# A change to a kernel

A Trainium2 kernel in raw Bass. Each change is traced through the code before it is run; then its result is given, and at the end why.

## The kernel

This version passes the check below. Parts that the changes do not touch are left out, as marked.

~~~python
import concourse.bass as bass
from concourse import mybir
from contextlib import ExitStack
def adaln_ffn_kernel(nc, head, fold_tail, tokens, gate_proj, mix_rows, language, out):
    F32 = mybir.dt.float32
    F32R = mybir.dt.float32r
    I32 = mybir.dt.int32
    U32 = mybir.dt.uint32
    ALU = mybir.AluOpType
    ACT = mybir.ActivationFunctionType
    AX = mybir.AxisListType
    P = 128
    BANK = 512
# ... lines 14 to 19 stand in the diff
    E1 = 8
    ER1 = gate_proj.shape[2] - E1
    R1 = ER1 // E1
    E2 = 4
    SMALL2 = MCOLS - D
    ER2 = SMALL2 - E2
    R2 = ER2 // E2
    COLS = MCOLS + ER1 + E1
# ... lines 28 to 61 stand in the diff
        ident = sb("ident", [P, P])
        ident_r = sb("ident_r", [P, P], F32R)
        lang_i = sb("lang_i", [P, TILES], I32)
# ... lines 65 to 98 stand in the diff
        ident_zero = sem("ident_zero")
        ident_made = sem("ident_made")
        ident_rounded = sem("ident_rounded")
        mask_zero = sem("mask_zero")
        mask_made = sem("mask_made")
        mask_sign = sem("mask_sign")
        expert_made = sem("expert_made")
        high_made = sem("high_made")
        low_made = sem("low_made")
        gate_high = sem("gate_high")
        gate_split = sem("gate_split")
        mix_high = sem("mix_high")
        mix_masked = sem("mix_masked")
        mix_split = sem("mix_split")
        warm = sem("warm")
        contracted = sem("contracted")
# ... lines 115 to 122 stand in the diff
        u_turned = sem("u_turned")
        ut_high_ready = sem("ut_high_ready")
        ut_low_ready = sem("ut_low_ready")
        y_small_ready = sem("y_small_ready")
        neg_max_ready = sem("neg_max_ready")
        y_exp_ready = sem("y_exp_ready")
# ... lines 129 to 142 stand in the diff
            def into_stage(buf, src, width, part=P):
                sp.dma_start(stage[0:part, buf, 0:width], src).then_inc(staged[buf], 16)
            sp.dma_start(stage[:, 0, FIRST_PART:HEAD_W], head[0, :, FIRST_PART:HEAD_W]).then_inc(first_staged, 16)
            into_stage(0, head[0, :, 0:FIRST_PART], FIRST_PART)
# ... lines 147 to 152 left out
            for q in range(2):
                sp.wait_ge(low_made, HEAD_LOADS + q - 1)
                into_stage(q, fold_tail[q], D)
            sp.wait_ge(gate_split, 1)
            into_stage(2, mix_rows, D, MIX)
# ... lines 158 to 180 stand in the diff
            pool.wait_ge(ident_zero, 1)
            nc.gpsimd.affine_select(out=ident[:, :], in_=ident[:, :], compare_op=ALU.not_equal, fill=1.0,
                                    base=0, pattern=[[-1, P]], channel_multiplier=1).then_inc(ident_made, 1)
            nc.gpsimd.iota(expert_no[:, :], pattern=[[1, E1]], base=0, channel_multiplier=0,
# ... lines 185 to 189 left out
            nc.gpsimd.affine_select(out=mix_is_low[:, :], in_=mix_is_low[:, :], compare_op=ALU.not_equal, fill=1.0,
                                    base=-(MIX - 1), pattern=[[0, 1]], channel_multiplier=1).then_inc(mask_made, 1)
# ... lines 192 to 195 left out
        def _(act):
            act.dma_start(lang_i[:, :], language).then_inc(lang_here, 16)
            def copy(out_, in_):
                return nc.scalar.activation(out_, in_, ACT.Copy)
            for k in range(KC):
                act.wait_ge(*((first_staged, 16) if k == 0 else (staged[k % HEAD_BUFS], 16 * (k // HEAD_BUFS + 1))))
                copy(st_high[:, 0:HEAD_TILES, k, :],
                     stage[:, k % HEAD_BUFS, MCOLS:HEAD_W].rearrange("p (s c) -> p s c", c=P))
                if k == 0:
                    copy(m_high[:, 0, FIRST_PART:MCOLS], stage[:, 0, FIRST_PART:MCOLS]).then_inc(high_made, 1)
                    act.wait_ge(staged[0], 16)
# ... lines 207 to 273 stand in the diff
                low_part(st_low[:, 0:HEAD_TILES, k, :],
                         stage[:, buf, MCOLS:HEAD_W].rearrange("p (s c) -> p s c", c=P),
                         st_high[:, 0:HEAD_TILES, k, :])
                if k == 0:
                    low_part(m_low[:, 0, FIRST_PART:MCOLS], stage[:, 0, FIRST_PART:MCOLS],
                             m_high[:, 0, FIRST_PART:MCOLS]).then_inc(low_made, 1)
                    dve.wait_ge(high_made, 2)
                    low_part(m_low[:, 0, 0:FIRST_PART], stage[:, 0, 0:FIRST_PART], m_high[:, 0, 0:FIRST_PART])\
# ... lines 282 to 304 stand in the diff
            nc.vector.tensor_scalar(mix_staged, mix_staged, mix_is_low[0:MIX, 0:1], None, ALU.mult)\
                .then_inc(mix_masked, 1)
            dve.wait_ge(mix_masked, 1)
            nc.vector.scalar_tensor_tensor(out=mix[:, :], in0=as_f32(mix[:, :]), scalar=mix_sign[0:MIX, 0:1],
                                           in1=mix_staged, op0=ALU.mult, op1=ALU.add).then_inc(mix_split, 1)
# ... lines 310 to 312 left out
            dve.wait_ge(vec, 1)
            nc.vector.tensor_tensor(lang_bias[:, :, :], lang_f[:, :].unsqueeze(2).to_broadcast([P, TILES, E1]),
                                    expert_no[:, :].unsqueeze(1).to_broadcast([P, TILES, E1]),
                                    ALU.is_equal).then_inc(vec, 1)
            dve.wait_ge(vec, 2)
# ... lines 318 to 392 stand in the diff
                return nc.tensor.matmul(out_, lhs, rhs, start=start, stop=stop, skip_group_check=True)
# ... lines 394 to 403 stand in the diff
                last = mm(turned[:, 1, :].rearrange("p (a c) -> p a c", a=4), ident_r[:, :],
                          ident_r[:, :].unsqueeze(1).to_broadcast([P, 4, P]), start=True, stop=True)
# ... lines 406 to 412 stand in the diff
                    if kind != LH:
                        pe.wait_ge(high_made if kind == HH else low_made, part + 1)
                    for s in range(HEAD_TILES):
# ... lines 416 to 423 left out
            for s in range(HEAD_TILES):
                for kind in (HH, HL, LH):
                    last = head_products(kind, s, KC - 1, ORDER)
                if s > 0:
                    last = mm(piece(s, (s - 1) // 3, (s - 1) % 3 * P, ((s - 1) % 3 + 1) * P),
                              ident_r[:, :], ident_r[:, :])
                last.then_inc(contracted, 1)
            def fold_tile(s, jq, par):
                pe.wait_ge(low_made, s - HEAD_TILES + HEAD_LOADS + 1)
                for k in range(KC):
                    for kind in (HH, HL, LH):
# ... lines 435 to 441 stand in the diff
            with pe_loop(FOLDS // 2) as j:
# ... lines 443 to 491 stand in the diff
    from concourse.bass_utils import run_bass_kernel_spmd
    P = 128
    x = np.asarray(inputs["x"])
    batch, seq, D = x.shape
    KC = D // P
    tokens = batch * seq
# ... lines 498 to 506 left out
    bm_t = Bm.transpose(0, 2, 1).reshape(-1, D)
    mix_rows = np.concatenate([bm_t, bm_t, bm_t, bf[None], bf[None]], axis=0)
    language = np.repeat(np.asarray(inputs["itok_B_0_7"]), seq).reshape(tiles, P).T
# ... lines 510 to 516 stand in the diff
    adaln_ffn_kernel(nc, *args, out)
    r = run_bass_kernel_spmd(nc, [arrays], core_ids=[0])
    return r.results[0]["out"].reshape(batch, seq, D)
~~~

## The check

Each version is built for the chip and then run in the instruction-level simulator with its race detector on. The run must end, and the outputs must be finite and agree with the reference within bounds. A version can fail by a data race, a semaphore race, a deadlock, NaN or inf, wrong values, a read of memory that it has not written, or a refusal by the build. The simulator fills memory that was never written with NaN and refuses most reads of bytes that still belong to an earlier tile. The race detector takes semaphore waits and drains, with what follows from them, as order. Queue order serves between TensorE's matmuls and transposes, except in the row-tile case below; on another engine it does not order a compute instruction's write after an earlier compute instruction's read, whatever the distance. It also counts as data races, when nothing orders them, two engines on one PSUM bank and 32-partition quadrant, reads included; two matmuls from different row tiles of one tiling mode into one bank and quadrant; and two Pool instructions in which different Q7 cores both read or both write the same 16 partitions, the cores being counted from each operand's start partition. A wait on an engine's compute instruction covers its earlier compute instructions. Most reads of SBUF or PSUM bytes last written under another tensor's name are refused, padding included.

## Change 1, to the kernel above

~~~diff
--- before.py
+++ after.py
@@ -14,6 +14,7 @@
     D = out.shape[1]
     KC = D // P
     TILES = out.shape[0] // P
+    PAIRS = TILES // 2
     HEAD_TILES = 2
     HEAD_W = head.shape[2]
     MCOLS = HEAD_W - HEAD_TILES * P
@@ -28,34 +29,45 @@
     MIX = mix_rows.shape[0]
     LANG_BIAS = 5.0
     WIDE = 3 * P
-    FOLD_CUT = (0, WIDE, 2 * WIDE, MCOLS)
-    TOKEN_CUT = (0, WIDE, 2 * WIDE, COLS)
+    CUT = (0, WIDE, 2 * WIDE, MCOLS)
+    TAIL = COLS - 2 * WIDE
     Z_TAIL = D - 2 * WIDE
+    TAIL_M = MCOLS - 2 * WIDE
     LOGIT2_AT = Z_TAIL
     PROJ2_AT = LOGIT2_AT + E2
     PROJ_AT = Z_TAIL + SMALL2
     LOGIT_AT = PROJ_AT + ER1
-    TURN_AT, LORA_AT = 10, 15
+    HALF = KC // 2
     WARM_UP = 6
     ORDER = (2, 0, 1)
     HEAD_BUFS = 3
-    FIRST_PART = FOLD_CUT[2]
+    FIRST_PART = CUT[2]
     HEAD_LOADS = KC + 1
     PAIR_STAGED = (KC + 2) // 3
     FOLDS = KC + 1 - HEAD_TILES
     SLOT = (2, 0)
-    FOLD_PIECES = (3 * (1 + (FOLDS + 1) // 2), 3 * (1 + FOLDS // 2))
+    X_SLOT = (1, 0)
+    X_STAGE = (1, 0)
+    B11, B21, B22 = range(3)
+    T2, T3, T1, T4 = range(4)
+    S2, S3, S1, S4 = range(4)
+    BANK_A, BANK_B, BANK_C, BANK_D, BANK_T, BANK_U, BANK_V = 3, 0, 1, 2, 4, 6, 7
     ctx = ExitStack()
     with ctx:
         def sb(name, shape, dt=F32):
             return ctx.enter_context(nc.sbuf_tensor(name, shape, dt))
         def sem(name):
             return ctx.enter_context(nc.semaphore(name))
-        c_high = sb("c_high", [P, 1 + KC, COLS], F32R)
-        c_low = sb("c_low", [P, 1 + KC, COLS], F32R)
+        c0_high = sb("c0_high", [P, MCOLS], F32R)
+        c0_low = sb("c0_low", [P, MCOLS], F32R)
+        ct_high = sb("ct_high", [P, KC, TAIL], F32R)
+        ct_low = sb("ct_low", [P, KC, TAIL], F32R)
+        cw_high = sb("cw_high", [P, 3, HALF, WIDE], F32R)
+        cw_low = sb("cw_low", [P, 3, HALF, WIDE], F32R)
         st_high = sb("st_high", [P, 3, KC, P], F32R)
         st_low = sb("st_low", [P, 3, KC, P], F32R)
         stage = sb("stage", [P, HEAD_BUFS, HEAD_W])
+        s_plain = sb("s_plain", [P, 4, HALF, P])
         mix = sb("mix", [MIX, D], F32R)
         mix_is_low = sb("mix_is_low", [P, 1])
         mix_sign = sb("mix_sign", [P, 1])
@@ -65,34 +77,41 @@
         lang_f = sb("lang_f", [P, TILES])
         expert_no = sb("expert_no", [P, E1])
         lang_bias = sb("lang_bias", [P, TILES, E1])
-        logits = sb("logits", [P, E1])
-        top = sb("top", [P, E1])
-        top_at = sb("top_at", [P, E1], U32)
-        top_at_f = sb("top_at_f", [P, 2])
-        pair_exp = sb("pair_exp", [P, 1])
-        pair_half = sb("pair_half", [P, 1])
-        pair_scale = sb("pair_scale", [P, 1])
-        gate_second = sb("gate_second", [P, E1])
-        gates = sb("gates", [P, E1])
-        u = sb("u", [P, ER1])
-        ut_high = sb("ut_high", [P, P], F32R)
-        ut_low = sb("ut_low", [P, P], F32R)
-        neg_max = sb("neg_max", [P, 1])
-        y_exp = sb("y_exp", [P, E2])
-        y_sum = sb("y_sum", [P, 1])
-        y_half = sb("y_half", [P, 1])
-        y_scale = sb("y_scale", [P, 1])
-        v = sb("v", [P, ER2])
-        v_rows = sb("v_rows", [P, MIX])
-        vt = sb("vt", [MIX, P], F32R)
+        logits = sb("logits", [P, 2, E1])
+        top = sb("top", [P, 2, E1])
+        top_at = sb("top_at", [P, 2, E1], U32)
+        top_at_f = sb("top_at_f", [P, 2, 2])
+        pair_exp = sb("pair_exp", [P, 2])
+        pair_half = sb("pair_half", [P, 2])
+        pair_scale = sb("pair_scale", [P, 2])
+        gate_second = sb("gate_second", [P, 2, E1])
+        gates = sb("gates", [P, 2, E1])
+        u = sb("u", [P, 2, ER1])
+        ut_high = sb("ut_high", [P, 2, P], F32R)
+        ut_low = sb("ut_low", [P, 2, P], F32R)
+        neg_max = sb("neg_max", [P, 2])
+        y_exp = sb("y_exp", [P, 2, E2])
+        y_sum = sb("y_sum", [P, 2])
+        y_half = sb("y_half", [P, 2])
+        y_scale = sb("y_scale", [P, 2])
+        v = sb("v", [P, 2, ER2])
+        v_rows = sb("v_rows", [P, 2, MIX])
+        vt = sb("vt", [MIX, 2, P], F32R)
+        with nc.sbuf_tensor("t_plain", [P, 4, HALF, WIDE], F32) as t_plain:
+            pass
+        rows = sb("rows", [P, 2, D])
+        sb("rows_rest", [P, 4 * HALF * WIDE - 2 * D])
         with nc.sbuf_tensor("m_high", [P, KC, MCOLS], F32R) as m_high, \
                 nc.sbuf_tensor("m_low", [P, KC, MCOLS], F32R) as m_low:
             pass
-        rows = sb("rows", [P, 2, D])
+        t_high = sb("t_high", [P, 4, HALF, WIDE], F32R)
+        t_low = sb("t_low", [P, 4, HALF, WIDE], F32R)
+        s_high = sb("s_high", [P, 4, HALF, P], F32R)
+        s_low = sb("s_low", [P, 4, HALF, P], F32R)
         sums = ctx.enter_context(nc.psum_tensor("sums", [P, 6, BANK], F32))
         turned = ctx.enter_context(nc.psum_tensor("turned", [P, 2, BANK], F32))
-        ut_psum = turned[:, 0, 0:P]
-        vt_psum = turned[0:MIX, 1, 0:P]
+        ut_psum = turned[:, 0, 0:2 * P].rearrange("p (t c) -> p t c", t=2)
+        vt_psum = turned[0:MIX, 1, 0:2 * P].rearrange("p (t c) -> p t c", t=2)
         staged = [sem(f"staged_{i}") for i in range(HEAD_BUFS)]
         first_staged = sem("first_staged")
         lang_here = sem("lang_here")
@@ -115,8 +134,30 @@
         fold_high = sem("fold_high")
         read_out = [sem("read_out_0"), sem("read_out_1")]
         vec = sem("vec")
+        t2_made = sem("t2_made")
+        t4_made = sem("t4_made")
+        t_rounded = sem("t_rounded")
+        t_split = sem("t_split")
         carried = sem("carried")
+        x_here = [sem("x_here_0"), sem("x_here_1")]
+        x_rounded = [sem("x_rounded_0"), sem("x_rounded_1")]
+        x_split = [sem("x_split_0"), sem("x_split_1")]
+        s1_made = sem("s1_made")
+        s_made = sem("s_made")
+        s_rounded = sem("s_rounded")
+        s_split = sem("s_split")
         narrow_ready = sem("narrow_ready")
+        p1_done = sem("p1_done")
+        p2_done = sem("p2_done")
+        p3_done = sem("p3_done")
+        p4_done = sem("p4_done")
+        p5_done = sem("p5_done")
+        p6_done = sem("p6_done")
+        p7_done = sem("p7_done")
+        r1_read = sem("r1_read")
+        u2_read = sem("u2_read")
+        u3_read = sem("u3_read")
+        r22_read = sem("r22_read")
         top_ready = sem("top_ready")
         pair_exp_ready = sem("pair_exp_ready")
         u_ready = sem("u_ready")
@@ -129,14 +170,26 @@
         v_ready = sem("v_ready")
         v_turned = sem("v_turned")
         vt_ready = sem("vt_ready")
-        z_ready = sem("z_ready")
-        rows_free = [sem("rows_free_0"), sem("rows_free_1")]
+        tails_done = sem("tails_done")
+        a_done = sem("a_done")
+        b_done = sem("b_done")
+        c_done = sem("c_done")
+        d_done = sem("d_done")
+        tails_out = sem("tails_out")
+        a_out = sem("a_out")
+        b_out = sem("b_out")
+        c_out = sem("c_out")
+        d_out = sem("d_out")
+        stored = [sem("stored_0"), sem("stored_1")]
+        ones_made = sem("ones_made")
         def as_f32(t):
             return t.bitcast(F32)
         def piece(par, p, a=0, b=BANK):
             return sums[:, 3 * par + p, a:b]
-        TPAR = (1, 0)
-        TPAIR = (FOLDS // 2, (FOLDS + 1) // 2)
+        def bank(n, a=0, b=WIDE):
+            return sums[:, n, a:b]
+        def both(a, b):
+            return sums[:, BANK_T:BANK_T + 2, a:b]
         block = ctx.enter_context(nc.Block())
         @block.sync
         def _(sp):
@@ -158,23 +211,32 @@
             for q in range(2, FOLDS):
                 sp.wait_ge(low_made, HEAD_LOADS + q - 1)
                 into_stage(q % 2, fold_tail[q], D)
-            def load_tokens(t, par):
-                sp.wait_ge(low_made, t + HEAD_LOADS + FOLDS - 1)
-                into_stage(par, tokens[t], D)
-            def store(t, j, odd):
-                sp.wait_ge(read_out[TPAR[odd]], 3 * j + FOLD_PIECES[TPAR[odd]] + 3)
-                sp.dma_start(out[bass.ds(t * P, P), :], rows[:, odd, :]).then_inc(rows_free[odd], 16)
-            load_tokens(0, TPAR[0])
-            load_tokens(1, TPAR[1])
-            with sp.Fori(0, TILES // 2 - 1) as j:
-                load_tokens(2 * j + 2, TPAR[0])
-                store(2 * j, j, 0)
-                load_tokens(2 * j + 3, TPAR[1])
-                store(2 * j + 1, j, 1)
-            store(TILES - 2, TILES // 2 - 1, 0)
-            store(TILES - 1, TILES // 2 - 1, 1)
-            sp.wait_ge(rows_free[0], 16 * (TILES // 2) + 1)
-            sp.wait_ge(rows_free[1], 16 * (TILES // 2) + 1)
+            def load_token(t, odd):
+                sp.dma_start(stage[:, X_STAGE[odd], 0:D], tokens[t]).then_inc(x_here[odd], 16)
+            def load_pair(j):
+                sp.wait_ge(s_made, 4 * j)
+                for odd in range(2):
+                    sp.wait_ge(x_split[odd], j)
+                    load_token(2 * j + odd, odd)
+            def store(j):
+                sp.wait_ge(tails_out, j + 1)
+                sp.wait_ge(a_out, j + 1)
+                sp.wait_ge(c_out, j + 1)
+                sp.dma_start(out[bass.ds(2 * j * P, P), :], rows[:, 0, :]).then_inc(stored[0], 16)
+                sp.wait_ge(b_out, j + 1)
+                sp.wait_ge(d_out, j + 1)
+                sp.dma_start(out[bass.ds((2 * j + 1) * P, P), :], rows[:, 1, :]).then_inc(stored[1], 16)
+            for odd in range(2):
+                sp.wait_ge(low_made, HEAD_LOADS + FOLDS - 1 + odd)
+                load_token(odd, odd)
+            load_pair(1)
+            with sp.Fori(0, PAIRS - 2) as j:
+                load_pair(j + 2)
+                store(j)
+            store(PAIRS - 2)
+            store(PAIRS - 1)
+            sp.wait_ge(stored[0], 16 * PAIRS)
+            sp.wait_ge(stored[1], 16 * PAIRS)
         @block.gpsimd
         def _(pool):
             nc.gpsimd.memset(ident[:, :], 0.0).then_inc(ident_zero, 1)
@@ -207,67 +269,112 @@
                     copy(m_high[:, 0, 0:FIRST_PART], stage[:, 0, 0:FIRST_PART]).then_inc(high_made, 1)
                 else:
                     copy(m_high[:, k, :], stage[:, k % HEAD_BUFS, 0:MCOLS]).then_inc(high_made, 1)
-            def round_tile(jq, par):
-                act.wait_ge(staged[par], 16 * (PAIR_STAGED + 1) + 16 * jq)
+            def round_tile(q):
+                par = q % 2
+                if q > 0:
+                    act.wait_ge(contracted, q + 1)
+                act.wait_ge(staged[par], 16 * (PAIR_STAGED + 1 + q // 2))
                 copy(st_high[:, SLOT[par], :, :].rearrange("p k c -> p (k c)"),
                      stage[:, par, 0:D]).then_inc(high_made, 1)
-            def fold_out(s, par):
+            def fold_out(s):
+                par = s % 2
                 act.wait_ge(contracted, s + 1)
-                for p in ORDER:
-                    a, b = FOLD_CUT[p], FOLD_CUT[p + 1]
-                    copy(c_high[:, s, a:b], piece(par, p, 0, b - a)).then_inc(fold_high, 1)
-            round_tile(0, 0)
+                if s == 0:
+                    for p in ORDER:
+                        copy(c0_high[:, CUT[p]:CUT[p + 1]], piece(par, p, 0, CUT[p + 1] - CUT[p])).then_inc(fold_high, 1)
+                    return
+                i = s - 1
+                copy(ct_high[:, i, 0:TAIL_M], piece(par, 2, 0, TAIL_M)).then_inc(fold_high, 1)
+                if i < HALF:
+                    copy(cw_high[:, B11, i, :], piece(par, 0, 0, WIDE))
+                    copy(t_plain[:, T2, i, :], piece(par, 0, 0, WIDE)).then_inc(fold_high, 1)
+                    copy(t_plain[:, T3, i, :], piece(par, 1, 0, WIDE)).then_inc(fold_high, 1)
+                else:
+                    copy(cw_high[:, B21, i - HALF, :], piece(par, 0, 0, WIDE))
+                    copy(t_plain[:, T4, i - HALF, :], piece(par, 0, 0, WIDE)).then_inc(fold_high, 1)
+                    copy(cw_high[:, B22, i - HALF, :], piece(par, 1, 0, WIDE)).then_inc(fold_high, 1)
+            round_tile(0)
             act.wait_ge(staged[2], 16 * (KC // HEAD_BUFS + 1))
-            copy(c_high[:, 1:1 + KC, MCOLS:COLS],
+            copy(ct_high[:, :, TAIL_M:TAIL],
                  stage[:, 2, 0:KC * (ER1 + E1)].rearrange("p (k c) -> p k c", k=KC)).then_inc(gate_high, 1)
             for s in range(HEAD_TILES):
-                fold_out(s, s)
+                fold_out(s)
             act.wait_ge(staged[2], 16 * (KC // HEAD_BUFS + 2))
             copy(mix[:, :], stage[0:MIX, 2, 0:D]).then_inc(mix_high, 1)
-            with act.Fori(0, FOLDS // 2) as j:
-                act.wait_ge(contracted, 2 * j + HEAD_TILES)
-                round_tile(j, 1)
-                fold_out(2 * j + HEAD_TILES, 0)
-                round_tile(j + 1, 0)
-                fold_out(2 * j + HEAD_TILES + 1, 1)
-            act.wait_ge(contracted, HEAD_TILES + FOLDS - 1)
-            round_tile(TPAIR[0], TPAR[0])
-            fold_out(KC, 0)
-            def round_next(t, j, odd):
-                act.wait_ge(contracted, t + KC + 1)
-                round_tile(j + 1 - (1 - odd) + TPAIR[1 - odd], TPAR[1 - odd])
-            def token_tile(t, j, odd, with_next=True):
-                par = TPAR[odd]
-                if with_next:
-                    round_next(t, j, odd)
-                act.wait_ge(top_ready, t + 1)
-                nc.scalar.activation(pair_exp[:, :], top[:, 0:1], ACT.Exp, bias=top[:, 1:2],
-                                     scale=-1.0).then_inc(pair_exp_ready, 1)
-                act.wait_ge(u_turned, t + 1)
-                copy(ut_high[:, :], ut_psum).then_inc(ut_high_ready, 1)
-                act.wait_ge(neg_max_ready, t + 1)
-                nc.scalar.activation(y_exp[:, :], piece(par, 2, LOGIT2_AT, LOGIT2_AT + E2), ACT.Exp,
-                                     bias=neg_max[:, 0:1], accum_out=y_sum[:, :]).then_inc(y_exp_ready, 1)
-                act.wait_ge(v_turned, t + 1)
-                copy(vt[:, :], vt_psum).then_inc(vt_ready, 1)
-                act.wait_ge(rows_free[odd], 16 * j + 1)
-                act.wait_ge(z_ready, 3 * t + 1)
-                copy(rows[:, odd, 0:WIDE], piece(par, 0, 0, WIDE)).then_inc(read_out[par], 1)
-                act.wait_ge(z_ready, 3 * t + 2)
-                copy(rows[:, odd, 2 * WIDE:D], piece(par, 2, 0, Z_TAIL)).then_inc(read_out[par], 1)
-            with act.Fori(0, TILES // 2 - 1) as j:
-                token_tile(2 * j, j, 0)
-                token_tile(2 * j + 1, j, 1)
-            token_tile(TILES - 2, TILES // 2 - 1, 0)
-            token_tile(TILES - 1, TILES // 2 - 1, 1, with_next=False)
+            for q in range(1, FOLDS):
+                round_tile(q)
+                fold_out(q + 1)
+            def round_x(j, odd):
+                act.wait_ge(x_here[odd], 16 * j + 16)
+                copy(st_high[:, X_SLOT[odd], :, :].rearrange("p k c -> p (k c)"),
+                     stage[:, X_STAGE[odd], 0:D]).then_inc(x_rounded[odd], 1)
+            def round_s(j, n):
+                act.wait_ge(s_made, 4 * j + n + 1)
+                copy(s_high[:, n, :, :], s_plain[:, n, :, :]).then_inc(s_rounded, 1)
+            def round_t(n):
+                if n == T2:
+                    act.wait_ge(t2_made, HALF)
+                if n == T4:
+                    act.wait_ge(t4_made, HALF)
+                copy(t_high[:, n, :, :], t_plain[:, n, :, :]).then_inc(t_rounded, 1)
+            round_x(0, 0)
+            act.wait_ge(contracted, KC)
+            round_x(0, 1)
+            fold_out(KC)
+            act.wait_ge(contracted, KC + 1)
+            def pair(j, first=False, last=False):
+                for n in (S2, S3, S1, S4):
+                    if first:
+                        round_t(n)
+                    else:
+                        if n == S2:
+                            act.wait_ge(p3_done, j)
+                    round_s(j, n)
+                act.wait_ge(top_ready, j + 1)
+                for t in range(2):
+                    ins = nc.scalar.activation(pair_exp[:, t:t + 1], top[:, t, 0:1], ACT.Exp, bias=top[:, t, 1:2],
+                                               scale=-1.0)
+                ins.then_inc(pair_exp_ready, 1)
+                if first:
+                    act.wait_ge(t_split, 2)
+                else:
+                    act.wait_ge(stored[1], 16 * j)
+                act.wait_ge(p1_done, j + 1)
+                copy(rows[:, 1, 0:WIDE], bank(BANK_A)).then_inc(r1_read, 1)
+                act.wait_ge(u_turned, j + 1)
+                copy(ut_high[:, :, :], ut_psum).then_inc(ut_high_ready, 1)
+                act.wait_ge(neg_max_ready, j + 1)
+                for t in range(2):
+                    ins = nc.scalar.activation(y_exp[:, t, :], sums[:, BANK_T + t, LOGIT2_AT:LOGIT2_AT + E2], ACT.Exp,
+                                               bias=neg_max[:, t:t + 1], accum_out=y_sum[:, t:t + 1])
+                ins.then_inc(y_exp_ready, 1)
+                if not last:
+                    act.wait_ge(p2_done, j + 1)
+                    round_x(j + 1, 0)
+                act.wait_ge(v_turned, j + 1)
+                copy(vt[:, :, :], vt_psum).then_inc(vt_ready, 1)
+                if not first:
+                    act.wait_ge(stored[0], 16 * j)
+                act.wait_ge(tails_done, j + 1)
+                copy(rows[:, :, 2 * WIDE:D], both(0, Z_TAIL)).then_inc(tails_out, 1)
+                if not last:
+                    act.wait_ge(p4_done, j + 1)
+                    round_x(j + 1, 1)
+                act.wait_ge(a_done, j + 1)
+                copy(rows[:, 0, 0:WIDE], bank(BANK_A)).then_inc(a_out, 1)
+            pair(0, first=True)
+            with act.Fori(1, PAIRS - 1) as j:
+                pair(j)
+            pair(PAIRS - 1, last=True)
         @block.vector
         def _(dve):
             dve.wait_ge(ident_made, 1)
             nc.vector.tensor_copy(ident_r[:, :], ident[:, :]).then_inc(ident_rounded, 1)
-            for i in range(2):
-                nc.vector.memset(v_rows[:, 3 * ER2 + i:3 * ER2 + i + 1], 1.0).then_inc(rows_free[i], 1)
+            nc.vector.memset(v_rows[:, :, 3 * ER2:3 * ER2 + 2], 1.0).then_inc(ones_made, 1)
             def low_part(dst, src, high):
                 return nc.vector.tensor_tensor(dst, src, as_f32(high), ALU.subtract)
+            def minus(dst, a, b):
+                return nc.vector.tensor_tensor(dst, a, b, ALU.subtract)
             for k in range(KC):
                 buf = k % HEAD_BUFS
                 dve.wait_ge(high_made, 1 if k == 0 else k + 2)
@@ -282,23 +389,47 @@
                         .then_inc(low_made, 1)
                 else:
                     low_part(m_low[:, k, :], stage[:, buf, 0:MCOLS], m_high[:, k, :]).then_inc(low_made, 1)
-            def low_tile(q, par):
+            def low_tile(q):
+                par = q % 2
                 dve.wait_ge(high_made, q + HEAD_LOADS + 1)
                 low_part(st_low[:, SLOT[par], :, :].rearrange("p k c -> p (k c)"), stage[:, par, 0:D],
                          st_high[:, SLOT[par], :, :].rearrange("p k c -> p (k c)")).then_inc(low_made, 1)
-            low_tile(0, 0)
+            def fold_out(s):
+                par = s % 2
+                dve.wait_ge(fold_high, 3 * s + 1)
+                if s == 0:
+                    for n, p in enumerate(ORDER):
+                        dve.wait_ge(fold_high, n + 1)
+                        low_part(c0_low[:, CUT[p]:CUT[p + 1]], piece(par, p, 0, CUT[p + 1] - CUT[p]),
+                                 c0_high[:, CUT[p]:CUT[p + 1]]).then_inc(read_out[par], 1)
+                    return
+                i = s - 1
+                low_part(ct_low[:, i, 0:TAIL_M], piece(par, 2, 0, TAIL_M), ct_high[:, i, 0:TAIL_M])\
+                    .then_inc(read_out[par], 1)
+                dve.wait_ge(fold_high, 3 * s + 2)
+                if i < HALF:
+                    low_part(cw_low[:, B11, i, :], piece(par, 0, 0, WIDE), cw_high[:, B11, i, :])\
+                        .then_inc(read_out[par], 1)
+                    dve.wait_ge(fold_high, 3 * s + 3)
+                    minus(t_plain[:, T1, i, :], piece(par, 1, 0, WIDE), t_plain[:, T2, i, :])\
+                        .then_inc(read_out[par], 1)
+                    return
+                i -= HALF
+                low_part(cw_low[:, B21, i, :], piece(par, 0, 0, WIDE), cw_high[:, B21, i, :])\
+                    .then_inc(read_out[par], 1)
+                dve.wait_ge(fold_high, 3 * s + 3)
+                low_part(cw_low[:, B22, i, :], piece(par, 1, 0, WIDE), cw_high[:, B22, i, :])
+                minus(t_plain[:, T2, i, :], piece(par, 1, 0, WIDE), t_plain[:, T1, i, :]).then_inc(t2_made, 1)
+                minus(t_plain[:, T3, i, :], piece(par, 1, 0, WIDE), t_plain[:, T3, i, :]).then_inc(read_out[par], 1)
+                dve.wait_ge(t2_made, i + 1)
+                minus(t_plain[:, T4, i, :], t_plain[:, T4, i, :], t_plain[:, T2, i, :]).then_inc(t4_made, 1)
+            low_tile(0)
             dve.wait_ge(gate_high, 1)
-            low_part(c_low[:, 1:1 + KC, MCOLS:COLS],
+            low_part(ct_low[:, :, TAIL_M:TAIL],
                      stage[:, 2, 0:KC * (ER1 + E1)].rearrange("p (k c) -> p k c", k=KC),
-                     c_high[:, 1:1 + KC, MCOLS:COLS]).then_inc(gate_split, 1)
-            def fold_out(s, par):
-                for i, p in enumerate(ORDER):
-                    a, b = FOLD_CUT[p], FOLD_CUT[p + 1]
-                    dve.wait_ge(fold_high, 3 * s + i + 1)
-                    low_part(c_low[:, s, a:b], piece(par, p, 0, b - a), c_high[:, s, a:b])\
-                        .then_inc(read_out[par], 1)
+                     ct_high[:, :, TAIL_M:TAIL]).then_inc(gate_split, 1)
             for s in range(HEAD_TILES):
-                fold_out(s, s)
+                fold_out(s)
             dve.wait_ge(mix_high, 1)
             dve.wait_ge(mask_sign, 1)
             mix_staged = stage[0:MIX, 2, 0:D]
@@ -318,75 +449,142 @@
             nc.vector.tensor_scalar(lang_bias[:, :, :], lang_bias[:, :, :], LANG_BIAS, None, ALU.mult)\
                 .then_inc(vec, 1)
             VEC_START = 3
-            with dve.Fori(0, FOLDS // 2) as j:
-                low_tile(2 * j + 1, 1)
-                fold_out(2 * j + HEAD_TILES, 0)
-                low_tile(2 * j + 2, 0)
-                fold_out(2 * j + HEAD_TILES + 1, 1)
-            low_tile(FOLDS, TPAR[0])
-            fold_out(KC, 0)
-            STEPS = 11
-            def token_tile(t, j, odd, with_next=True):
-                par = TPAR[odd]
-                base = STEPS * t + VEC_START
+            for q in range(1, FOLDS):
+                low_tile(q)
+                fold_out(q + 1)
+            def split_x(j, odd):
+                dve.wait_ge(x_rounded[odd], j + 1)
+                low_part(st_low[:, X_SLOT[odd], :, :].rearrange("p k c -> p (k c)"), stage[:, X_STAGE[odd], 0:D],
+                         st_high[:, X_SLOT[odd], :, :].rearrange("p k c -> p (k c)")).then_inc(x_split[odd], 1)
+            def add_s(j):
+                def block_of(odd, h):
+                    return stage[:, X_STAGE[odd], h * HALF * P:(h + 1) * HALF * P]
+                def s_of(n):
+                    return s_plain[:, n, :, :].rearrange("p k c -> p (k c)")
+                dve.wait_ge(x_here[0], 16 * j + 16)
+                dve.wait_ge(x_here[1], 16 * j + 16)
+                nc.vector.tensor_tensor(s_of(S1), block_of(1, 0), block_of(1, 1), ALU.add).then_inc(s1_made, 1)
+                dve.wait_ge(s1_made, j + 1)
+                minus(s_of(S2), s_of(S1), block_of(0, 0)).then_inc(s_made, 1)
+                minus(s_of(S3), block_of(0, 0), block_of(1, 0)).then_inc(s_made, 2)
+                dve.wait_ge(s_made, 4 * j + 1)
+                minus(s_of(S4), block_of(0, 1), s_of(S2)).then_inc(s_made, 1)
+            def split_s(j, n):
+                dve.wait_ge(s_rounded, 4 * j + n + 1)
+                low_part(s_low[:, n, :, :], s_plain[:, n, :, :], s_high[:, n, :, :]).then_inc(s_split, 1)
+            def split_t(n):
+                dve.wait_ge(t_rounded, n + 1)
+                low_part(t_low[:, n, :, :], t_plain[:, n, :, :], t_high[:, n, :, :]).then_inc(t_split, 1)
+            split_x(0, 0)
+            split_x(0, 1)
+            add_s(0)
+            fold_out(KC)
+            STEPS = 14
+            def pair(j, first=False, last=False):
+                base = STEPS * j + VEC_START
                 step = [0]
                 def link(ins):
                     step[0] += 1
                     ins.then_inc(vec, 1)
                     dve.wait_ge(vec, base + step[0])
-                def narrow(a, b):
-                    return piece(par, 2, a, b)
-                dve.wait_ge(narrow_ready, t + 1)
-                link(nc.vector.tensor_tensor(logits[:, :], narrow(LOGIT_AT, LOGIT_AT + E1),
-                                             lang_bias[:, t, :], ALU.add))
+                for n in (S2, S3, S1):
+                    if first:
+                        split_t(n)
+                    split_s(j, n)
+                if not first:
+                    split_s(j, S4)
+                dve.wait_ge(narrow_ready, j + 1)
+                link(nc.vector.tensor_tensor(logits[:, :, :], both(LOGIT_AT, LOGIT_AT + E1),
+                                             lang_bias[:, bass.ds(2 * j, 2), :], ALU.add))
                 dve.sem_inc(carried, 1)
-                link(nc.vector.max(top[:, :], logits[:, :]))
+                nc.vector.max(top[:, 0, :], logits[:, 0, :])
+                link(nc.vector.max(top[:, 1, :], logits[:, 1, :]))
                 dve.sem_inc(carried, 1)
-                nc.vector.max_index(top_at[:, :], top[:, :], logits[:, :]).then_inc(top_ready, 1)
-                dve.wait_ge(top_ready, t + 1)
-                link(nc.vector.tensor_copy(top_at_f[:, :], top_at[:, 0:2]))
-                dve.wait_ge(pair_exp_ready, t + 1)
+                nc.vector.max_index(top_at[:, 0, :], top[:, 0, :], logits[:, 0, :])
+                nc.vector.max_index(top_at[:, 1, :], top[:, 1, :], logits[:, 1, :]).then_inc(top_ready, 1)
+                dve.wait_ge(top_ready, j + 1)
+                link(nc.vector.tensor_copy(top_at_f[:, :, :], top_at[:, :, 0:2]))
+                dve.wait_ge(pair_exp_ready, j + 1)
                 link(nc.vector.tensor_scalar(pair_half[:, :], pair_exp[:, :], 0.5, 0.5, ALU.mult, ALU.add))
                 nc.vector.reciprocal(pair_scale[:, :], pair_half[:, :])
-                link(nc.vector.tensor_scalar(gate_second[:, :], expert_no[:, :], top_at_f[:, 1:2], pair_exp[:, 0:1],
-                                             ALU.is_equal, ALU.mult))
-                link(nc.vector.scalar_tensor_tensor(out=gates[:, :], in0=expert_no[:, :], scalar=top_at_f[:, 0:1],
-                                                    in1=gate_second[:, :], op0=ALU.is_equal, op1=ALU.add))
-                nc.vector.scalar_tensor_tensor(
-                    out=u[:, :].rearrange("p (e r) -> p e r", e=E1),
-                    in0=narrow(PROJ_AT, PROJ_AT + ER1).rearrange("p (e r) -> p e r", e=E1),
-                    scalar=pair_scale[:, 0:1], in1=gates[:, :].unsqueeze(2).to_broadcast([P, E1, R1]),
-                    op0=ALU.mult, op1=ALU.mult).then_inc(u_ready, 1)
-                dve.wait_ge(ut_high_ready, t + 1)
-                low_part(ut_low[:, :], ut_psum, ut_high[:, :]).then_inc(ut_low_ready, 1)
-                dve.wait_ge(y_small_ready, t + 1)
-                nc.vector.tensor_reduce(neg_max[:, :], narrow(LOGIT2_AT, LOGIT2_AT + E2), AX.X, ALU.max,
+                nc.vector.tensor_scalar(gate_second[:, 0, :], expert_no[:, :], top_at_f[:, 0, 1:2],
+                                        pair_exp[:, 0:1], ALU.is_equal, ALU.mult)
+                link(nc.vector.tensor_scalar(gate_second[:, 1, :], expert_no[:, :], top_at_f[:, 1, 1:2],
+                                             pair_exp[:, 1:2], ALU.is_equal, ALU.mult))
+                nc.vector.scalar_tensor_tensor(out=gates[:, 0, :], in0=expert_no[:, :], scalar=top_at_f[:, 0, 0:1],
+                                               in1=gate_second[:, 0, :], op0=ALU.is_equal, op1=ALU.add)
+                link(nc.vector.scalar_tensor_tensor(out=gates[:, 1, :], in0=expert_no[:, :],
+                                                    scalar=top_at_f[:, 1, 0:1], in1=gate_second[:, 1, :],
+                                                    op0=ALU.is_equal, op1=ALU.add))
+                for t in range(2):
+                    ins = nc.vector.scalar_tensor_tensor(
+                        out=u[:, t, :].rearrange("p (e r) -> p e r", e=E1),
+                        in0=sums[:, BANK_T + t, PROJ_AT:PROJ_AT + ER1].rearrange("p (e r) -> p e r", e=E1),
+                        scalar=pair_scale[:, t:t + 1], in1=gates[:, t, :].unsqueeze(2).to_broadcast([P, E1, R1]),
+                        op0=ALU.mult, op1=ALU.mult)
+                ins.then_inc(u_ready, 1)
+                if first:
+                    split_t(T4)
+                    split_s(j, S4)
+                else:
+                    dve.wait_ge(stored[0], 16 * j)
+                dve.wait_ge(r1_read, j + 1)
+                dve.wait_ge(p6_done, j + 1)
+                nc.vector.tensor_tensor(rows[:, 0, WIDE:2 * WIDE], bank(BANK_B), rows[:, 1, 0:WIDE], ALU.add)\
+                    .then_inc(u2_read, 1)
+                dve.wait_ge(ut_high_ready, j + 1)
+                low_part(ut_low[:, :, :], ut_psum, ut_high[:, :, :]).then_inc(ut_low_ready, 1)
+                dve.wait_ge(y_small_ready, j + 1)
+                nc.vector.tensor_reduce(neg_max[:, :], both(LOGIT2_AT, LOGIT2_AT + E2), AX.X, ALU.max,
                                         negate=True).then_inc(neg_max_ready, 1)
-                dve.wait_ge(y_exp_ready, t + 1)
+                dve.wait_ge(y_exp_ready, j + 1)
                 link(nc.vector.tensor_scalar(y_half[:, :], y_sum[:, :], 0.5, None, ALU.mult))
                 link(nc.vector.reciprocal(y_scale[:, :], y_half[:, :]))
-                link(nc.vector.scalar_tensor_tensor(
-                    out=v[:, :].rearrange("p (e r) -> p e r", e=E2),
-                    in0=narrow(PROJ2_AT, PROJ2_AT + ER2).rearrange("p (e r) -> p e r", e=E2),
-                    scalar=y_scale[:, 0:1], in1=y_exp[:, :].unsqueeze(2).to_broadcast([P, E2, R2]),
-                    op0=ALU.mult, op1=ALU.mult))
-                link(nc.vector.tensor_copy(
-                    v_rows[:, 0:2 * ER2].bitcast(F32R).rearrange("p (a c) -> p a c", a=2),
-                    v[:, :].unsqueeze(1).to_broadcast([P, 2, ER2])))
-                link(nc.vector.tensor_tensor(v_rows[:, 2 * ER2:3 * ER2], v[:, :], v_rows[:, 0:ER2], ALU.subtract))
-                assert step[0] == STEPS, step
-                dve.sem_inc(v_ready, 1)
-                if with_next:
-                    low_tile(t + FOLDS + 1, TPAR[1 - odd])
-                dve.wait_ge(rows_free[odd], 16 * j + 1)
-                dve.wait_ge(z_ready, 3 * t + 3)
-                nc.vector.tensor_copy(rows[:, odd, WIDE:2 * WIDE], piece(par, 1, 0, WIDE))\
-                    .then_inc(read_out[par], 1)
-            with dve.Fori(0, TILES // 2 - 1) as j:
-                token_tile(2 * j, j, 0)
-                token_tile(2 * j + 1, j, 1)
-            token_tile(TILES - 2, TILES // 2 - 1, 0)
-            token_tile(TILES - 1, TILES // 2 - 1, 1, with_next=False)
+                for t in range(2):
+                    ins = nc.vector.scalar_tensor_tensor(
+                        out=v[:, t, :].rearrange("p (e r) -> p e r", e=E2),
+                        in0=sums[:, BANK_T + t, PROJ2_AT:PROJ2_AT + ER2].rearrange("p (e r) -> p e r", e=E2),
+                        scalar=y_scale[:, t:t + 1], in1=y_exp[:, t, :].unsqueeze(2).to_broadcast([P, E2, R2]),
+                        op0=ALU.mult, op1=ALU.mult)
+                link(ins)
+                for t in range(2):
+                    ins = nc.vector.tensor_copy(
+                        v_rows[:, t, 0:2 * ER2].bitcast(F32R).rearrange("p (a c) -> p a c", a=2),
+                        v[:, t, :].unsqueeze(1).to_broadcast([P, 2, ER2]))
+                link(ins)
+                nc.vector.tensor_tensor(v_rows[:, :, 2 * ER2:3 * ER2], v[:, :, :], v_rows[:, :, 0:ER2], ALU.subtract)\
+                    .then_inc(v_ready, 1)
+                if not first:
+                    dve.wait_ge(stored[1], 16 * j)
+                dve.wait_ge(p7_done, j + 1)
+                nc.vector.tensor_tensor(rows[:, 1, WIDE:2 * WIDE], bank(BANK_B), rows[:, 1, 0:WIDE], ALU.add)\
+                    .then_inc(u3_read, 1)
+                if not last:
+                    split_x(j + 1, 0)
+                    add_s(j + 1)
+                dve.wait_ge(u3_read, j + 1)
+                dve.wait_ge(p5_done, j + 1)
+                nc.vector.tensor_tensor(rows[:, 1, WIDE:2 * WIDE], bank(BANK_C), rows[:, 1, WIDE:2 * WIDE], ALU.add)\
+                    .then_inc(r22_read, 1)
+                if not last:
+                    split_x(j + 1, 1)
+                dve.wait_ge(r22_read, j + 1)
+                dve.wait_ge(d_done, j + 1)
+                nc.vector.tensor_tensor(rows[:, 1, WIDE:2 * WIDE], bank(BANK_D), rows[:, 1, WIDE:2 * WIDE], ALU.add)\
+                    .then_inc(d_out, 1)
+                dve.wait_ge(b_done, j + 1)
+                nc.vector.tensor_tensor(rows[:, 1, 0:WIDE], bank(BANK_B), rows[:, 1, 0:WIDE], ALU.add)\
+                    .then_inc(b_out, 1)
+                dve.wait_ge(c_done, j + 1)
+                nc.vector.tensor_tensor(rows[:, 0, WIDE:2 * WIDE], bank(BANK_C), rows[:, 0, WIDE:2 * WIDE], ALU.add)\
+                    .then_inc(c_out, 1)
+                assert step[0] <= STEPS, step
+                for _ in range(STEPS - step[0]):
+                    dve.sem_inc(vec, 1)
+            pair(0, first=True)
+            with dve.Fori(1, PAIRS - 1) as j:
+                pair(j)
+            pair(PAIRS - 1, last=True)
         @block.tensor
         def _(pe):
             def mm(out_, lhs, rhs, start=False, stop=False):
@@ -394,10 +592,10 @@
             def pe_loop(count):
                 return nc.Fori(0, count, engines=(mybir.EngineType.PE,), hint_back_edge=True)
             HH, HL, LH = range(3)
-            def product(kind, slot, k, par, p, cut, high, low):
+            def fold_product(kind, slot, k, par, p):
                 lhs = (st_high, st_high, st_low)[kind]
-                rhs = (high, low, high)[kind]
-                return mm(piece(par, p, 0, cut[p + 1] - cut[p]), lhs[:, slot, k, :], rhs[:, cut[p]:cut[p + 1]],
+                rhs = (m_high, m_low, m_high)[kind]
+                return mm(piece(par, p, 0, CUT[p + 1] - CUT[p]), lhs[:, slot, k, :], rhs[:, k, CUT[p]:CUT[p + 1]],
                           start=k == 0 and kind == HH, stop=k == KC - 1 and kind == LH)
             pe.wait_ge(ident_rounded, 1)
             for _ in range(WARM_UP):
@@ -406,7 +604,7 @@
             last.then_inc(warm, 1)
             def head_products(kind, s, k, pieces):
                 for p in pieces:
-                    last = product(kind, s, k, s, p, FOLD_CUT, m_high[:, k, :], m_low[:, k, :])
+                    last = fold_product(kind, s, k, s, p)
                 return last
             for part, pieces in enumerate(((2,), (0, 1))):
                 for kind in (HH, HL, LH):
@@ -435,7 +633,7 @@
                         for i, p in enumerate(ORDER):
                             if k == 0 and kind == HH:
                                 pe.wait_ge(read_out[par], 3 * jq + i + 1)
-                            product(kind, SLOT[par], k, par, p, FOLD_CUT, m_high[:, k, :], m_low[:, k, :])
+                            fold_product(kind, SLOT[par], k, par, p)
                 d = s - 1
                 mm(sums[:, 3 * par + d // 3, bass.ds(d % 3 * P, P)], ident_r[:, :], ident_r[:, :])\
                     .then_inc(contracted, 1)
@@ -443,49 +641,89 @@
                 fold_tile(2 * j + HEAD_TILES, j, 0)
                 fold_tile(2 * j + HEAD_TILES + 1, j, 1)
             fold_tile(KC, FOLDS // 2, 0)
-            def token_tile(t, j, odd):
-                par = TPAR[odd]
-                slot = SLOT[par]
-                def part(kind, k, p):
-                    return product(kind, slot, k, par, p, TOKEN_CUT, c_high[:, 1 + k, :], c_low[:, 1 + k, :])
-                def wide_parts(steps):
-                    for n in steps:
-                        if n == 3 * (KC - 1):
-                            pe.wait_ge(read_out[0], FOLD_PIECES[0])
-                        for p in (0, 1):
-                            last = part(n % 3, n // 3, p)
-                    return last
-                pe.wait_ge(low_made, t + HEAD_LOADS + FOLDS + 1)
-                pe.wait_ge(read_out[par], 3 * j + FOLD_PIECES[par])
-                for k in range(KC):
-                    if k == KC - 1:
-                        pe.wait_ge(read_out[0], FOLD_PIECES[0] - 2)
-                    for kind in (HH, HL, LH):
-                        last = part(kind, k, 2)
-                last.then_inc(narrow_ready, 1)
-                wide_parts(range(0, TURN_AT))
-                pe.wait_ge(u_ready, t + 1)
-                nc.tensor.transpose(ut_psum, u[:, :], ident[:, :]).then_inc(u_turned, 1)
-                wide_parts(range(TURN_AT, LORA_AT))
-                pe.wait_ge(ut_low_ready, t + 1)
-                parts = ((ut_high, c_high), (ut_high, c_low), (ut_low, c_high))
-                for lhs, rhs in parts:
-                    last = mm(piece(par, 2, 0, MCOLS - 2 * WIDE), lhs[:, :], rhs[:, 0, 2 * WIDE:MCOLS])
-                last.then_inc(y_small_ready, 1)
-                wide_parts(range(LORA_AT, 3 * KC)).then_inc(contracted, 1)
-                pe.wait_ge(v_ready, t + 1)
-                nc.tensor.transpose(vt_psum, v_rows[:, :], ident[:, :]).then_inc(v_turned, 1)
-                for lhs, rhs in parts:
-                    for p in (0, 1):
-                        mm(piece(par, p, 0, WIDE), lhs[:, :], rhs[:, 0, p * WIDE:(p + 1) * WIDE])
-                pe.wait_ge(vt_ready, t + 1)
-                for p, a, b in ((0, 0, WIDE), (2, 2 * WIDE, D), (1, WIDE, 2 * WIDE)):
-                    mm(piece(par, p, 0, b - a), vt[:, :], mix[:, a:b]).then_inc(z_ready, 1)
             pe.wait_ge(gate_split, 1)
             pe.wait_ge(mix_split, 1)
-            with pe_loop(TILES // 2) as j:
-                token_tile(2 * j, j, 0)
-                token_tile(2 * j + 1, j, 1)
+            pe.wait_ge(read_out[1], 3 * (1 + FOLDS // 2))
+            def tail(odd, first_wait):
+                for k in range(KC):
+                    if k == KC - 1 and first_wait:
+                        pe.wait_ge(read_out[0], 3 * (1 + FOLDS // 2) + 1)
+                    for kind in (HH, HL, LH):
+                        lhs = (st_high, st_high, st_low)[kind]
+                        rhs = (ct_high, ct_low, ct_high)[kind]
+                        last = mm(bank(BANK_T + odd, 0, TAIL), lhs[:, X_SLOT[odd], k, :], rhs[:, k, :],
+                                  start=k == 0 and kind == HH, stop=k == KC - 1 and kind == LH)
+                return last
+            def wide(n, a_high, a_low, a_at, b_high, b_low, b_at, fresh):
+                for k in range(HALF):
+                    for kind in (HH, HL, LH):
+                        lhs = (a_high, a_high, a_low)[kind]
+                        rhs = (b_high, b_low, b_high)[kind]
+                        last = mm(bank(n), lhs[:, a_at[0], a_at[1] + k, :], rhs[:, b_at, k, :],
+                                  start=fresh and k == 0 and kind == HH, stop=k == HALF - 1 and kind == LH)
+                return last
+            def of_x(n, odd, h, b_at, fresh):
+                return wide(n, st_high, st_low, (X_SLOT[odd], h * HALF), cw_high, cw_low, b_at, fresh)
+            def lora(n, t, a, b, fresh=False):
+                for i, (lhs, rhs) in enumerate(((ut_high, c0_high), (ut_high, c0_low), (ut_low, c0_high))):
+                    last = mm(bank(n, 0, b - a), lhs[:, t, :], rhs[:, a:b], start=fresh and i == 0)
+                return last
+            def mixed(n, t, a, b):
+                return mm(bank(n, 0, b - a), vt[:, t, :], mix[:, a:b])
+            with pe_loop(PAIRS) as j:
+                pe.wait_ge(tails_out, j)
+                pe.wait_ge(x_split[0], j + 1)
+                tail(0, True)
+                pe.wait_ge(x_split[1], j + 1)
+                tail(1, False).then_inc(narrow_ready, 1)
+                pe.wait_ge(a_out, j)
+                of_x(BANK_A, 0, 0, B11, True).then_inc(p1_done, 1)
+                pe.wait_ge(read_out[0], 3 * (2 + FOLDS // 2))
+                pe.wait_ge(t_split, T2 + 1)
+                pe.wait_ge(s_split, 4 * j + S2 + 1)
+                pe.wait_ge(b_out, j)
+                wide(BANK_B, s_high, s_low, (S2, 0), t_high, t_low, T2, True).then_inc(p6_done, 1)
+                pe.wait_ge(u_ready, j + 1)
+                for t in range(2):
+                    last = nc.tensor.transpose(ut_psum[:, t, :], u[:, t, :], ident[:, :])
+                last.then_inc(u_turned, 1)
+                pe.wait_ge(r1_read, j + 1)
+                of_x(BANK_A, 0, 1, B21, False).then_inc(p2_done, 1)
+                pe.wait_ge(ut_low_ready, j + 1)
+                for t in range(2):
+                    last = lora(BANK_T + t, t, 2 * WIDE, MCOLS)
+                last.then_inc(y_small_ready, 1)
+                pe.wait_ge(t_split, T3 + 1)
+                pe.wait_ge(s_split, 4 * j + S3 + 1)
+                pe.wait_ge(u2_read, j + 1)
+                wide(BANK_B, s_high, s_low, (S3, 0), t_high, t_low, T3, False).then_inc(p7_done, 1)
+                lora(BANK_A, 0, 0, WIDE)
+                pe.wait_ge(t_split, T1 + 1)
+                pe.wait_ge(s_split, 4 * j + S1 + 1)
+                pe.wait_ge(c_out, j)
+                wide(BANK_C, s_high, s_low, (S1, 0), t_high, t_low, T1, True).then_inc(p5_done, 1)
+                pe.wait_ge(d_out, j)
+                lora(BANK_D, 1, WIDE, 2 * WIDE, fresh=True)
+                pe.wait_ge(v_ready, j + 1)
+                for t in range(2):
+                    last = nc.tensor.transpose(vt_psum[:, t, :], v_rows[:, t, :], ident[:, :])
+                last.then_inc(v_turned, 1)
+                pe.wait_ge(t_split, T4 + 1)
+                pe.wait_ge(u3_read, j + 1)
+                wide(BANK_B, st_high, st_low, (X_SLOT[1], HALF), t_high, t_low, T4, False).then_inc(p4_done, 1)
+                pe.wait_ge(vt_ready, j + 1)
+                for t in range(2):
+                    last = mixed(BANK_T + t, t, 2 * WIDE, D)
+                last.then_inc(tails_done, 1)
+                lora(BANK_B, 1, 0, WIDE)
+                pe.wait_ge(s_split, 4 * j + S4 + 1)
+                pe.wait_ge(r22_read, j + 1)
+                wide(BANK_C, s_high, s_low, (S4, 0), cw_high, cw_low, B22, False).then_inc(p3_done, 1)
+                lora(BANK_C, 0, WIDE, 2 * WIDE)
+                mixed(BANK_A, 0, 0, WIDE).then_inc(a_done, 1)
+                mixed(BANK_D, 1, WIDE, 2 * WIDE).then_inc(d_done, 1)
+                mixed(BANK_B, 1, 0, WIDE).then_inc(b_done, 1)
+                mixed(BANK_C, 0, WIDE, 2 * WIDE).then_inc(c_done, 1)
 def kernel(**inputs):
     import numpy as np
     import concourse.bacc as bacc
@@ -510,7 +748,7 @@
     arrays = dict(head=head, fold_tail=fold_tail, tokens=x_t, gate_proj=gate_proj, mix_rows=mix_rows,
                   language=language)
     arrays = {n: np.ascontiguousarray(a) for n, a in arrays.items()}
-    nc = bacc.Bacc("TRN2", target_bir_lowering=False, num_devices=1)
+    nc = bacc.Bacc("TRN2", target_bir_lowering=False, num_devices=1, dynamic_dma_scratch_size=2048)
     args = [nc.dram_tensor(n, a.shape, mybir.dt.from_np(a.dtype), kind="ExternalInput").ap()
             for n, a in arrays.items()]
     out = nc.dram_tensor("out", (tokens, D), mybir.dt.float32, kind="ExternalOutput").ap()
~~~

### Trace

1. The diff, in order.
- Constants: `CUT`, `TAIL`, `HALF`, slot tables (`X_SLOT`, `X_STAGE`), T/S orders, bank numbers 3, 0, 1, 2, 4, 6, 7.
- SBUF: `c_high/c_low` become `c0_*`, `ct_*`, `cw_*`; `s_plain` is added; small tiles double; `t_plain` is freed and `rows` plus `rows_rest` cover it; `t_*` and `s_*` cover `m_high/m_low`; `ut_psum/vt_psum` double.
- Semaphores: `t2_made`, `t4_made`, `t_rounded`, `t_split`, `x_*`, `s_*`, `p1..p7_done`, `*_read`, `*_out`, `stored`.
- Sync: token loads and stores by pair.
- ACT: fold readout into `cw_high`, `t_plain`; `round_x`, `round_s`, `round_t`, `pair`.
- DVE: `minus`, the fold sums T1 to T4, `add_s`, splits, `pair`.
- PE: tails, seven half products per pair, lora and mix parts.
- Build: `dynamic_dma_scratch_size=2048`.

2. Shapes. `turned[:, 0, ...]` holds the transpose of `u`, so ER1 = 128. The two tail columns and the 3-piece cuts suggest D = 1024, giving KC = 8, HALF = 4, FOLDS = 7. R2 is not printed; R2 = 8 gives MCOLS = 1060, TAIL = 428 and MIX = 98.

3. Space? With those sizes: `c0` 8480, `ct` 27392, `cw` 36864, `st` 24576, `stage` 15792, `s_plain` 8192, `mix` 4096, identities and masks 1032, narrow tiles about 5560, `t_plain` 24576, `m` 67840. That is 224400 bytes, plus 40 bytes per tile and 32 for the language tiles; 32 tiles give 225712. The Trainium skill's SBUF page gives 224 KiB active with a 16 KiB scratch carved out; with 2048 bytes of scratch 227328 remain. It fits for these assumed sizes, narrowly. Since R2 and TILES are not printed, the total cannot be settled further.

4. Overlays? `rows` (2048 floats) covers T2 (0 to 1535) and part of T3. The first write, ACT's `rows[:, 1, 0:WIDE]`, stands after `act.wait_ge(t_split, 2)`, which follows both readers of T2 and T3. DVE's first `rows` write waits `r1_read`. `t_high` over `m_high` is written after `contracted >= KC + 1` = 9, the last fold tile. Both close.

5. Fold slots. `round_tile(1)` writes slot 0 after contracted 2; q = 2 writes slot 2 after contracted 3 (tile s = 2 done); q = 6 waits 7. Stage waits for q = 6 are `staged[0] >= 16 * 7`. Token 0 goes to stage 1 after `low_made >= 15`, the split of q = 5; token 1 goes to stage 0 after 16, q = 6. `round_x(0, 1)` writes slot 0 after contracted 8, s = 7 done. All hold.

6. Fold readout banks. Each s adds 3 to `fold_high` and 3 to `read_out[par]`. For s = 2, ACT copies piece 2, then piece 0 twice, then piece 1; DVE touches each piece only after ACT's last copy of it, at 3s+1, 3s+2, 3s+3. For s = 8 the third `read_out` stands on the T3 minus, the last PSUM read. The PE waits 12 on `read_out[1]` before banks 3 to 5, and 13 then 15 on `read_out[0]`. No bank conflict here.

7. Values. For i < 4: T2 holds B11, T3 holds B12, T1 = B12 − B11. For i >= 4: T2 = B22 − T1, T3 = B22 − B12, T4 = B21 − T2. The sign of T4 fits its addition in bank 0. The writes over T2 at s = 8 follow the T1 read at s = 4 through `read_out`, tile 6 and `contracted`.

8. Who orders the final T values before ACT's `round_t`? DVE at s = 8, i = 3 issues:
 `minus(t_plain[:, T2, i, :], ...).then_inc(t2_made, 1)`,
 `minus(t_plain[:, T3, i, :], ...).then_inc(read_out[par], 1)`,
 then waits `t2_made >= 4` and issues T4 with `t4_made`.
 ACT in `pair(0, first=True)` runs n = 0, 1, 2, 3. For n = T2 = 0 it waits `t2_made >= HALF` = 4. For n = T3 = 1 `round_t` has no wait, since only `n == T2` and `n == T4` do.

9. Could another wait cover T3? Between the two copies ACT runs `round_s(0, S2)`, waiting `s_made >= 1`. DVE calls `add_s(0)` before `fold_out(KC)`, so that semaphore is already 4 and says nothing of s = 8. The earlier `contracted >= 9` is the PE's and precedes the DVE reads. `t2_made` = 4 covers DVE up to the T2 minus; the T3 minus comes one instruction later. ACT never waits `read_out`. `t4_made >= 4`, which would cover it, is waited only at n = 3, after T3 has been copied. Thus ACT's `copy(t_high[:, T3], t_plain[:, T3])` reads bytes [T3, 3, :] that DVE writes with nothing between. In time the T2 and S2 copies probably let DVE finish, so values may be right, but the order is absent.

10. T1 for comparison: its last write is at s = 4, covered by `fold_high`/`contracted` chains. It closes.

11. The S path. `s_made` goes 1, 3, 4 per pair; ACT's waits 4j+1 to 4j+4 each cover their S. `add_s(j+1)` overwrites `s_plain` after `split_s` reads, covered by later `link` waits on `vec`. `s_high` is rewritten after `p3_done >= j`, the last S product. These hold for j = 0, 1 and the last.

12. Token buffers. `round_x(j+1, 0)` follows `p2_done`, the last read of slot 1; `round_x(j+1, 1)` follows `p4_done`. `load_pair(j+2)` waits `s_made >= 4(j+2)` and both splits, all met in pair j without `store(j)`, so no cycle appears. Stores wait for all three parts of each row; `stored` holds back rewriting.

13. Forecast: the count and slot checks hold, and no hang is met. The missing order between DVE's last T3 minus and ACT's T3 rounding is in the instruction streams on every schedule, so the race detector should report a data race on `t_plain`. Space remains a lesser risk.

Verdict before the run: it fails with a data race (chance of passing: 7 in 100).

### Result

The version failed with a data race.

~~~text
RaceCondition: Single-core race (core 0)
READ(t_plain) without proper synchronization with prior op WRITE(t_plain) which is DVE instruction #76, but this READ is only synchronized with DVE instructions through #75.
Prior Instruction I-543 : DVE TensorTensor out=[dt.float32@t_plain_set+2688:[[6144, 128], [1, 384]]] in=[dt.float32@sums_set+512:[[3072, 128], [1, 384]], dt.float32@t_plain_set+2688:[[6144, 128], [1, 384]]] op=AluOpType.subtract  update:S[read_out_0]++1
Current Instruction I-286 : ACT Activation out=[dt.float32r@t_high_set+1536:[[6144, 128], [1, 1536]]] in=[dt.float32@t_plain_set+1536:[[6144, 128], [1, 1536]], 0, 1, 0] func=ActivationFunctionType.Copy  update:S[t_rounded]++1
~~~

## Trying a fix

Steps 8 and 9 found this. I-286 is `round_t(T3)`; DVE #76, I-543, is the T3 `minus`, and #75 the T2 one that `t2_made` covers. ACT needs a wait counting I-543's own `read_out[0]` increment, the fifteenth; that keeps the PSUM-release order.

~~~diff
--- before.py
+++ after.py
@@ -315,4 +315,6 @@
                 if n == T2:
                     act.wait_ge(t2_made, HALF)
+                if n == T3:
+                    act.wait_ge(read_out[0], 3 * (2 + FOLDS // 2))
                 if n == T4:
                     act.wait_ge(t4_made, HALF)
~~~

With FOLDS = 7 the count is 15: five even fold tiles of three increments, the last on I-543, so the T3 copy now follows every T3 write. T1 is older and already covered. DVE reaches I-543 without needing `round_t`, so no cycle arises, and nothing increments `read_out[0]` afterwards. The remaining risk is a second race or wrong values in the pair stage, which the first report stopped short of. Chance of passing: 80 in 100.

The patched version passed the check.

The pass confirms that the added wait closes the race; the patched version was not run on a chip. It is a cure: the fifteenth `read_out[0]` increment stands on the last T3 writer itself, so the T3 copy waits for no later instruction. No part of the change is lost, and no other printed copy in `round_t` needs mending: T1 is older, and T4 has its own wait.

## Why change 1 failed

The deciding rule, from the check: a wait on an engine's compute instruction covers it and its earlier compute instructions, not later ones. Before the change ACT read no fold result written by DVE: ACT wrote `c_high` from PSUM, DVE wrote `c_low`, and ACT waited for no `read_out`.

The skill's overview calls unsynchronised access by independent engines a real hazard. On a chip the T2 and S2 copies likely give DVE time to finish, so actual damage is unclear; not run.

The trace in hindsight. Steps 8 and 9 decided it, and the message and the pass bear them out. The byte total in step 3 recounts to 224400, or 225712 with 32 tiles, against 227328, but R2 and TILES there were assumed. That the simulator ran shows that the build had space, and the row length 6144 in the message confirms HALF = 4. The remark that timing probably hides the fault stays unproved. No second fault showed; the patched version supports the closed steps within the check.

To carry over. When several tiles are finished by consecutive instructions and handed to another engine, check for each reader that its wait, directly or through a chain of waits, stands on that tile's last writer or a later compute instruction of the same engine, not on the neighbour just before it.
